# A change to a kernel

A Trainium2 kernel in raw Bass. Each change is traced through the code before it is run; then its result is given, and at the end why.

## The inputs

From the reference program:

~~~python
kernel_name = 'mk_adj_resnorm_d2_adj_r2_100cc3'
~~~

The reference program's inputs, by name, type and shape:

~~~text
x: float32 [8, 1024, 64]
adj: float32 [1024, 1024]
L0_gnn_weight: float32 [320, 64]
L0_gnn_bias: float32 [64]
L1_gnn_Wh: float32 [8, 64, 128]
L1_gnn_bh: float32 [8, 128]
L1_gnn_W_out: float32 [1024, 64]
L1_gnn_b_out: float32 [64]
~~~

## The kernel

This version passes the check below. Parts that the changes do not touch are left out, as marked.

~~~python
from contextlib import ExitStack
import concourse.bass as bass
from concourse import mybir
P = 128
ALU = mybir.AluOpType
ACT = mybir.ActivationFunctionType
F32 = mybir.dt.float32
F32R = mybir.dt.float32r
I32 = mybir.dt.int32
AX_X = mybir.AxisListType.X
NEG_INF = -1e16
NEVER = 1e30
LOWEST = -3e38
SLOPE = 0.01
EPS = 1e-5
BANK = 512
class Job:
    def __init__(self, pair, odd, shift=0):
        n = odd + shift
        self.pair = pair + n // 2
        self.odd = n % 2
        self.at = (pair, odd)
    def back(self, n):
        return Job(self.at[0], self.at[1], -n)
    def count(self, each, plus=0):
        return self.pair * (2 * each) + (self.odd * each + plus)
def wait(eng, sem, value):
    if isinstance(value, int) and value <= 0:
        return
    eng.wait_ge(sem, value)
def program(nc, x, adj, w0, b0, wh, bh, wout, bout, out):
    B, N, C = x.shape
    H, _, D = wh.shape
    NT = N // P
    HT = NT // 2
    JOBS1 = B * H
    JOBS = JOBS1 + B
    assert 2 * C == P and D == P and N == 2 * BANK and H % 2 == 0 and B % 2 == 0
    with ExitStack() as ctx:
        def sb(name, shape, dt=F32, to=ctx):
            return to.enter_context(nc.sbuf_tensor(name, shape, dt))
        def sem(name):
            return ctx.enter_context(nc.semaphore(name))
        w_dram = nc.dram_tensor("w_scratch", [H, C, 2, D], F32, kind="Internal").ap()
        x1_dram = nc.dram_tensor("x1_scratch", [B, P, NT * C], F32, kind="Internal").ap()
# ... lines 46 to 58 left out
def prologue(nc, ctx, sem, env):
    x, adj, w0, b0, wh, bh, bout = (env[k] for k in ("x", "adj", "w0", "b0", "wh", "bh", "bout"))
    B, N, C, H, NT = (env[k] for k in ("B", "N", "C", "H", "NT"))
# ... lines 62 to 64 left out
    BC = B * C
    NP = B // 2
    assert B == NT and B == H
    with ExitStack() as tmp:
        def sb(name, shape, dt=F32):
            return tmp.enter_context(nc.sbuf_tensor(name, shape, dt))
        bank = tmp.enter_context(nc.psum_tensor("pro_psum", [P, 8, BANK], F32))
# ... lines 72 to 84 left out
        stat = sb("stat", [P, 2, 4, B])
# ... lines 86 to 139 left out
        def adj_banks(t):
            return bank[:, 2 * (t % 2):2 * (t % 2) + 2, :].rearrange("p a (j n) -> p (a j) n", n=P)
        def x1_banks(t):
            return bank[:, 4 + 2 * (t % 2):6 + 2 * (t % 2), :].rearrange("p a (b n) -> p (a b) n", n=P)
        def u_banks(t):
            return bank[:, 4 * (t % 2):4 * (t % 2) + 4, 0:4 * C].rearrange("p b (k n) -> p b k n", k=2)
        m_bank = bank[:, 6, :].rearrange("p (h k c) -> p h k c", k=2, c=C)
        @block.sync
        def _(sp):
# ... lines 149 to 151 left out
            for k, part in enumerate((w_hi, w_lo)):
                sp.dma_start(w_dram[:, :, k, :].rearrange("h c d -> c h d"), part.bitcast(F32)).then_inc(s_wst, 16)
            sp.wait_ge(s_wst, 32)
            for t in range(NT):
# ... lines 156 to 165 left out
        def _(act):
            for k in range(2):
                act.dma_start(wk[k * C:(k + 1) * C], w0.rearrange("(k c) o -> c k o", c=C)).then_inc(s_wk, 16)
            for b in range(B):
                act.dma_start(x0[:, :, b * C:(b + 1) * C],
                              x[b].rearrange("(t p) c -> p t c", p=P)).then_inc(s_x[b // 2], 16)
            act.dma_start(bias0[:], b0.rearrange("(a c) -> a c", a=1).broadcast_to([P, C])).then_inc(s_w, 16)
            act.dma_start(out_bias[:], bout.rearrange("(a c) -> a c", a=1).broadcast_to([P, C])).then_inc(s_w, 16)
            act.dma_start(w_rows, wh.rearrange("h c d -> c h d")).then_inc(s_w, 16)
            act.dma_start(bias_rows[:], bh).then_inc(s_w, 16)
# ... lines 176 to 201 left out
            def high_part(t):
                act.wait_ge(s_t1, t + 1)
                nc.scalar.activation(x_hi[:, :, t * P:(t + 1) * P], x1_banks(t), ACT.Copy).then_inc(s_hi, 1)
# ... lines 205 to 211 left out
        @block.gpsimd
        def _(pool):
            nc.gpsimd.memset(ident[:], 0.0)
            nc.gpsimd.memset(wbd[:], 0.0)
            nc.gpsimd.memset(sel[:], 0.0)
            nc.gpsimd.memset(half[:], -0.5).then_inc(s_blank, 1)
            pool.wait_ge(s_blank, 1)
            nc.gpsimd.affine_select(out=ident[:], in_=ident[:], compare_op=ALU.not_equal, fill=1.0, base=0,
                                    pattern=[[-1, P]], channel_multiplier=1).then_inc(s_id, 1)
            pool.wait_ge(s_w, 64)
            for t in range(NT):
                pool.wait_ge(s_ud, t + 1)
                nc.gpsimd.tensor_tensor(x0[:, t].rearrange("p (b c) -> p b c", b=B),
                                        x0[:, t].rearrange("p (b c) -> p b c", b=B),
                                        bias0[:].rearrange("p (a c) -> p a c", a=1).broadcast_to([P, B, C]),
                                        ALU.add).then_inc(s_own, 1)
            for t in range(NT):
                pool.wait_ge(s_sum, t + 1)
                nc.gpsimd.tensor_scalar(stat[:, t % 2, 1], stat[:, t % 2, 0], -1.0 / C, 0.0,
                                        ALU.mult, ALU.add).then_inc(s_lp, 1)
                pool.wait_ge(s_ssq, t + 1)
                nc.gpsimd.tensor_scalar(stat[:, t % 2, 3], stat[:, t % 2, 2], 1.0 / C, EPS,
                                        ALU.mult, ALU.add).then_inc(s_lp, 1)
                pool.wait_ge(s_lp, 3 * t + 2)
                nc.gpsimd.tensor_tensor(stat[:, t % 2, 3], stat[:, t % 2, 3], half[:], ALU.pow).then_inc(s_lp, 1)
        @block.vector
        def _(dve):
# ... lines 239 to 248 left out
            for k, part in enumerate(diagonal):
                nc.vector.tensor_tensor(wbd[part, 2, k, :], wk[part, 1, :], wk[part, 3, :], ALU.add).then_inc(s_wbd, 1)
                nc.vector.tensor_tensor(wbd[part, 1, k, :], wk[part, 2, :], wk[part, 4, :], ALU.add).then_inc(s_wbd, 1)
            dve.wait_ge(s_wbd, 4)
            for k, part in enumerate(diagonal):
# ... lines 254 to 256 left out
            for k, part in enumerate(diagonal):
                nc.vector.tensor_tensor(wbd[part, 1, k, :], wbd[part, 1, k, :], wbd[part, 1, k, :],
                                        ALU.add).then_inc(s_wbd, 1)
            for t in range(NT):
                dve.wait_ge(s_ahi, t + 1)
# ... lines 262 to 277 left out
            for t in range(NT):
                nc.vector.tensor_tensor(diag_tiles[:, t, :], graph[:, t, t * P:(t + 1) * P], ident[:],
                                        ALU.mult).then_inc(s_bad, 1)
            dve.wait_ge(s_bad, 2 * NT)
            nc.vector.reduce_sum(diag[:], diag_tiles, AX_X).then_inc(s_bad, 1)
# ... lines 283 to 289 left out
            def residual(t):
                dve.wait_ge(s_av, NT + t + 1)
                if t == 0:
                    dve.wait_ge(s_own, NT)
                nc.vector.tensor_tensor(resid[:, t % 2].rearrange("p b c -> p (b c)"), bank[:, t % 2, :], x0[:, t],
                                        ALU.add).then_inc(s_r, 1)
                dve.wait_ge(s_r, t + 1)
                nc.vector.reduce_sum(stat[:, t % 2, 0], resid[:, t % 2], AX_X).then_inc(s_sum, 1)
            def low_part(t):
                dve.wait_ge(s_hi, t + 1)
                nc.vector.tensor_tensor(x_lo[:, :, t * P:(t + 1) * P], x1_banks(t),
                                        x_hi[:, :, t * P:(t + 1) * P].bitcast(F32), ALU.subtract).then_inc(s_lo, 1)
            residual(0)
            for t in range(NT):
# ... lines 304 to 307 left out
                nc.vector.tensor_tensor(cen[:, k], resid[:, k],
                                        stat[:, k, 1].rearrange("p (b c) -> p b c", c=1).broadcast_to([P, B, C]),
                                        ALU.add).then_inc(s_cen, 1)
                if t >= 2:
                    low_part(t - 2)
# ... lines 313 to 320 left out
                dve.wait_ge(s_sq, t + 1)
                nc.vector.reduce_sum(stat[:, k, 2], sq[:, k], AX_X).then_inc(s_ssq, 1)
                if t + 1 < NT:
                    residual(t + 1)
# ... lines 325 to 330 left out
                nc.vector.tensor_tensor(x1[:, k], cen[:, k].rearrange("p b (k c) -> p b k c", k=1).broadcast_to([P, B, 2, C]),
                                        stat[:, k, 3].rearrange("p (b k c) -> p b k c", c=1, k=1).broadcast_to([P, B, 2, C]),
                                        ALU.mult).then_inc(s_x1, 1)
            low_part(NT - 1)
        @block.tensor
        def _(pe):
            pe.wait_ge(s_id, 1)
            for b in range(NP):
                for t in range(2 * b, 2 * b + 2):
# ... lines 340 to 342 left out
                    for j in range(NT):
                        last = nc.tensor.transpose(adj_banks(t)[:, j, :], graph[:, t, j * P:(j + 1) * P], ident[:])
                    last.then_inc(s_tr, 1)
                pe.wait_ge(s_x[b], 32)
                if b >= 2:
                    pe.wait_ge(s_xtc, b - 1)
                for t in range(NT):
                    last = nc.tensor.transpose(x1_banks(b)[:, t, :], x0[:, t, b * P:(b + 1) * P], ident[:])
                last.then_inc(s_xtr, 1)
            pe.wait_ge(s_wbd, 8)
            pe.wait_ge(s_xtc, NP)
            pe.wait_ge(s_alo, NT)
            for t in range(NT):
                if t >= 2:
                    pe.wait_ge(s_ud, t - 1)
                for b in range(NP):
                    last = nc.tensor.matmul(bank[:, 4 * (t % 2) + b, 0:4 * C], xt[:, b, t * P:(t + 1) * P],
                                            wbd[:, 0:2].rearrange("p k b c -> p (k b c)"), start=True, stop=True)
                last.then_inc(s_u, 1)
            pe.wait_ge(s_ud, NT)
            def adj_product(t, hi, lo, fresh):
                for j in range(NT):
# ... lines 365 to 375 left out
                    last = nc.tensor.matmul(bank[:, t % 2, :], adj_lo[:, j, cols], hi[:, j, :], start=False,
                                            stop=(j == NT - 1))
                last.then_inc(s_av, 1)
            for t in range(NT):
                if t >= 2:
# ... lines 381 to 386 left out
            def turn_x1(t):
                pe.wait_ge(s_x1, t + 1)
                if t >= 2:
                    pe.wait_ge(s_lo, t - 1)
                for b in range(B):
                    last = nc.tensor.transpose(x1_banks(t)[:, b, :], x1[:, t % 2, b].rearrange("p k c -> p (k c)"),
                                               ident[:])
                last.then_inc(s_t1, 1)
            for t in range(NT):
                if t >= 2:
                    pe.wait_ge(s_r, t - 1)
                adj_product(t, v_hi, v_lo, t == 0)
                if t == 0:
                    pe.wait_ge(s_wtc, 2)
                    for h in range(H):
                        wt = w_t[:, h].rearrange("p k c -> p (k c)")
                        last = nc.tensor.matmul(m_bank[:, h // 2, h % 2, :], wt, w_t[:, h, 0, :], start=True, stop=True)
                    last.then_inc(s_m, 1)
                    pe.wait_ge(s_bad, 2 * NT + 5)
                    nc.tensor.transpose(bank[0:1, 2, 0:P], bad[:, 3:4], ident[:]).then_inc(s_badt, 1)
# ... lines 407 to 410 left out
def attention(nc, ctx, sem, env):
    wout, out = (env[k] for k in ("wout", "out"))
    B, N, C, H, D, NT, HT, JOBS1, JOBS = (env[k] for k in ("B", "N", "C", "H", "D", "NT", "HT", "JOBS1", "JOBS"))
# ... lines 414 to 416 left out
    def sb(name, shape, dt=F32):
        return ctx.enter_context(nc.sbuf_tensor(name, shape, dt))
    def ps(name, shape):
        return ctx.enter_context(nc.psum_tensor(name, shape, F32))
# ... lines 421 to 445 left out
    fin, fin2 = (head_neg[:, k].rearrange("p (t c) -> p t c", c=C) for k in range(2))
    x1_b, y_out = (head_act[:, k].rearrange("p (t c) -> p t c", c=C) for k in range(2))
    h_now = m_table[:].rearrange("p h k c -> p (h k c)").bitcast(F32)
    stat = sb("fstat", [P, 4, NT])
    idle = sb("idle", [P, NT])
    consts = sb("consts", [P, 5, NT])
    s_scores = sem("scores_ready")
    s_gated = sem("gated_ready")
# ... lines 454 to 482 left out
    s_fin = sem("fin_ready")
    s_fd = sem("final_steps_dve")
    s_fs = sem("final_sums")
    s_fp = sem("final_steps_pool")
    s_m = sem("m_loaded")
    s_xr = [sem(f"x_rows_loaded{k}") for k in range(2)]
    s_wl = [sem(f"w_loaded{k}") for k in range(2)]
    s_x1 = sem("x1_b_loaded")
    s_store = sem("out_stored")
    s_consts = sem("consts_ready")
    s_gen = sem("general_dve")
    def kind(n):
        return 0 if n < 0 or n >= JOBS else 1 if n < JOBS1 else 2
    def run(eng, body):
        def one(n):
            body(Job(n // 2, n % 2), kind(n + 1), kind(n), kind(n - 1), kind(n - 2))
        for n in range(2):
            one(n)
        with eng.Fori(1, JOBS1 // 2 - 1) as pair:
            for odd in range(2):
                body(Job(pair, odd), 1, 1, 1, 1)
        for n in range(JOBS1 - 2, JOBS1 + 2):
            one(n)
        with eng.Fori(JOBS1 // 2 + 1, JOBS // 2 - 1) as pair:
            for odd in range(2):
                body(Job(pair, odd), 2, 2, 2, 2)
        for n in range(JOBS - 2, JOBS + 2):
            one(n)
    def pair_ahead(job):
        return job.odd == 0 and not (isinstance(job.pair, int) and job.pair >= JOBS1 // 2 - 1)
    def own_rows(job):
        return slice(job.odd * C, (job.odd + 1) * C)
    def batch(job, k):
        return job.pair // (H // 2) if k == 1 else (job.pair - JOBS1 // 2) * 2 + job.odd
    def head(job):
        return (job.pair % (H // 2)) * 2 + job.odd
    recip_dram = nc.dram_tensor("recip_scratch", [2, N], F32, kind="Internal").ap()
    block = ctx.enter_context(nc.Block())
    @block.sync
    def _(sp):
        def load_m(pair):
            sp.wait_ge(s_y, pair * 2)
            sp.dma_start(m_now[:].bitcast(F32),
                         m_table[:, pair % (H // 2)].bitcast(F32).rearrange("p k c -> p (k c)")).then_inc(s_m, 16)
        def move_low(job):
            sp.wait_ge(s_ylow, job.count(2, 2))
            other = slice((1 - job.odd) * C, (2 - job.odd) * C)
            sp.dma_start(y_parts[other, job.odd].bitcast(F32), y_raw[own_rows(job), :]).then_inc(s_ylo[job.odd], 16)
        def load_rows(job):
            wait(sp, s_mixed, job.count(2, -2))
            sp.dma_start(x_rows[:, job.odd], x1_dram[batch(job, 1)]).then_inc(s_xr[job.odd], 16)
        def load_weights(job):
            wait(sp, s_out1, job.count(1, -1))
            sp.dma_start(bias_now[:, job.odd], head_bias[:, head(job)]).then_inc(s_wl[job.odd], 16)
            for k in range(2):
                sp.dma_start(w_now[k * C:(k + 1) * C, job.odd].bitcast(F32), w_dram[head(job)]
                             ).then_inc(s_wl[job.odd], 16)
            sp.dma_start(wout_now[:, job.odd], wout.rearrange("(h d) c -> h d c", h=H)[head(job)]
                         ).then_inc(s_wl[job.odd], 16)
        def spread_recip(job, a):
            row = recip_dram[job.odd, a * BANK:(a + 1) * BANK]
            sp.wait_ge(s_recip, job.count(2, a + 1))
            with nc.allow_non_contiguous_dma(reason="512 numbers"):
                sp.dma_start(row.rearrange("(t p) -> p t", p=P), recip[:, job.odd, a * HT:(a + 1) * HT]
                             ).then_inc(s_rst, 16)
            sp.wait_ge(s_rst, job.count(32, 16 * a + 16))
            sp.dma_start(recip_b[:], row.rearrange("(k n) -> k n", k=1).broadcast_to([P, BANK])
                         ).then_inc(s_rbc[a], 16)
        def body(job, nxt, now, bef, bef2):
            if now == 1 and pair_ahead(job):
                load_m(job.pair + 1)
            if now == 1:
                load_rows(job)
            if bef:
                spread_recip(job.back(1), 0)
            if nxt == 1:
                move_low(job.back(-1))
            if now == 1:
                load_weights(job)
            if bef:
                spread_recip(job.back(1), 1)
            if bef2 == 2:
                j2 = job.back(2)
                b = batch(j2, 2)
                sp.wait_ge(s_fd, j2.count(5, 5 - 5 * JOBS1))
                sp.dma_start(out[b].rearrange("(t p) c -> p t c", p=P), y_out).then_inc(s_store, 16)
            if bef == 2:
                j1 = job.back(1)
                if isinstance(j1.pair, int) and j1.pair == JOBS1 // 2 and j1.odd == 0:
                    sp.wait_ge(s_out1, JOBS1)
                wait(sp, s_fd, j1.count(5, 0 - 5 * JOBS1))
                sp.dma_start(x1_b.rearrange("p t c -> p (t c)"), x1_dram[batch(j1, 2)]).then_inc(s_x1, 16)
        move_low(Job(0, 0))
        run(sp, body)
        sp.wait_ge(s_store, 16 * B)
    @block.tensor
    def _(pe):
        def y_product(pair, a):
            cols = slice(a * BANK, (a + 1) * BANK)
            b = pair // (H // 2)
            nc.tensor.matmul(small[:], m_now[:], x_hi[:, b, cols], start=True, stop=False)
            nc.tensor.matmul(small[:], m_now[:], x_lo[:, b, cols], start=False, stop=True).then_inc(s_y, 1)
        def h_product(job, a):
            b = batch(job, 2)
            pe.wait_ge(s_acc, b * H + H)
            nc.tensor.matmul(small[:], sel[:, a], h_acc[:, b], start=True, stop=True).then_inc(s_h, 1)
        def post_product(job, k, a):
            if k == 1:
                pe.wait_ge(s_nlo, job.count(2, a + 1))
                pe.wait_ge(s_wl[job.odd], job.pair * 64 + 64)
                nc.tensor.matmul(small[:], w_now[:, job.odd, 0], mixed_hi[:], start=True, stop=False)
                nc.tensor.matmul(small[:], w_now[:, job.odd, 0], mixed_lo[:], start=False, stop=False)
                nc.tensor.matmul(small[:], w_now[:, job.odd, 1], mixed_hi[:], start=False,
                                 stop=True).then_inc(s_post, 1)
            else:
                pe.wait_ge(s_norm, job.count(2, a + 1))
                for i in range(HT):
                    last = nc.tensor.matmul(small[:, i * C:(i + 1) * C], mixed_n[:, i * P:(i + 1) * P],
                                            dup[:], start=True, stop=True)
                last.then_inc(s_post, 1)
        def post_free(job, k, a):
            if k == 1:
                wait(pe, s_raw, job.count(2, a + 1))
            elif k == 2:
                pe.wait_ge(s_fin, job.count(2, a + 1 - 2 * JOBS1))
        def body(job, nxt, now, bef, bef2):
            j1, j2, jn = job.back(1), job.back(2), job.back(-1)
            def mix(t):
                a, pair = t // HT, t % HT
                if pair == 0:
                    pe.wait_ge(s_prob_t, j1.count(NT, a * HT + HT))
                    wait(pe, s_norm, j1.count(2, a))
                if t == 0:
                    if bef == 1:
                        pe.wait_ge(s_xr[j1.odd], j1.pair * 16 + 16)
                    else:
                        pe.wait_ge(s_hrc, j1.count(1, 1 - JOBS1))
                for e in range(2):
                    m = 2 * pair + e
                    last = nc.tensor.matmul(mixed[e * C:(e + 1) * C, :], x_rows[:, j1.odd, m * C:(m + 1) * C],
                                            prob_t[:, a, m, :], start=(pair == 0), stop=(pair == HT - 1))
                if pair == HT - 1:
                    last.then_inc(s_mixed, 1)
            for t in range(NT):
                if bef and t % HT == HT - 1:
                    mix(t)
                if now:
                    wait(pe, s_gated, job.count(NT, t - 1))
                    if t == 0 and now == 1:
                        pe.wait_ge(s_yhi, job.count(1, 1))
# ... lines 633 to 637 left out
                    for a in range(2):
                        cols = slice(a * BANK, (a + 1) * BANK)
                        lhs = y_parts[:, job.odd, t * P:(t + 1) * P]
                        nc.tensor.matmul(scores[:, t % 2, cols], lhs, x_hi[:, b, cols], start=True, stop=False)
                        last = nc.tensor.matmul(scores[:, t % 2, cols], lhs, x_lo[:, b, cols], start=False, stop=True)
                    last.then_inc(s_scores, 1)
                if bef and 0 < t % HT < HT - 1:
                    mix(t)
                if (t >= 3 and now) or (t < 3 and bef):
                    pe.wait_ge(s_prob, job.count(NT, t - 2))
                    wait(pe, s_prob_t, job.count(NT, t - 3))
                    for m in range(NT):
                        last = nc.tensor.transpose(turned[:, m, :], prob[:, (t - 3) % 4, m * P:(m + 1) * P], ident[:])
                    last.then_inc(s_turned, 1)
                if t == 1 and bef2:
                    post_free(j2, bef2, 0)
                    post_product(j2, bef2, 1)
                if t == 3 and bef2 == 1:
                    pe.wait_ge(s_act, j2.count(2, 2))
                    for a in range(2):
                        last = nc.tensor.matmul(small[a * C:(a + 1) * C, :], wout_now[:, j2.odd], head_act[:, a],
                                                start=True, stop=True)
                    last.then_inc(s_out1, 1)
                if t == 3 and now == 2:
                    if bef2 == 1:
# ... lines 663 to 665 left out
                    for i in range(HT):
                        last = nc.tensor.transpose(small[:, i * P:(i + 1) * P], h_now[:, i * P:(i + 1) * P], ident[:])
                    last.then_inc(s_hrow, 1)
                if t == (4 if nxt == 2 else 5) and bef2 == 1:
                    pe.wait_ge(s_acc, j2.count(1, 1))
# ... lines 671 to 676 left out
                if t in (4, 5) and nxt == 2:
                    if t == 4 and now == 2:
                        pe.wait_ge(s_hrc, job.count(1, 1 - JOBS1))
                    wait(pe, s_hhi, jn.count(2, t - 4 - 2 * JOBS1))
                    h_product(jn, t - 4)
                if t == 7 and bef:
# ... lines 683 to 698 left out
    def _(act):
        def y_copy(pair, a):
            act.wait_ge(s_y, pair * 2 + (a + 1))
            nc.scalar.activation(y_raw[:, a * BANK:(a + 1) * BANK], small[:], ACT.Copy).then_inc(s_yraw, 1)
        def y_high(job):
            rows = own_rows(job)
            act.wait_ge(s_yraw, job.pair * 2 + 2)
            nc.scalar.activation(y_parts[rows, job.odd], y_raw[rows, :], ACT.Copy).then_inc(s_yhi, 1)
        def h_high(job, a):
            cols = slice(a * BANK, (a + 1) * BANK)
            act.wait_ge(s_h, job.count(2, a + 1 - 2 * JOBS1))
            wait(act, s_hrow, job.count(1, -JOBS1))
            rows = slice(a * C, (a + 1) * C)
            nc.scalar.activation(h_now[rows, :], small[rows, :], ACT.Copy)
            nc.scalar.activation(y_parts[:, job.odd, cols], small[:], ACT.Copy)
            if isinstance(job.pair, int) and job.pair == JOBS1 // 2 and job.odd == 0:
                act.wait_ge(s_ylo[1], JOBS1 // 2 * 16)
            wait(act, s_hlo, job.count(2, a - 1 - 2 * JOBS1))
            nc.scalar.activation(y_raw[:, cols], small[:], ACT.Copy).then_inc(s_hhi, 1)
        def mixed_high(job, a):
            act.wait_ge(s_norm, job.count(2, a + 1))
            wait(act, s_post, job.count(2, a))
            nc.scalar.activation(mixed_hi[:], mixed_n[:], ACT.Copy).then_inc(s_nhi, 1)
        def head_out(job, a):
            act.wait_ge(s_post, job.count(2, a + 1))
            wait(act, s_out1, job.count(1, 0))
            nc.scalar.activation(head_act[:, a], small[:], ACT.Relu, bias=bias_now[:, job.odd, 0:1], scale=1.0)
            nc.scalar.activation(head_neg[:, a], small[:], ACT.Relu, bias=bias_now[:, job.odd, 1:2],
                                 scale=-SLOPE).then_inc(s_raw, 1)
        def body(job, nxt, now, bef, bef2):
            j1, j2, jn = job.back(1), job.back(2), job.back(-1)
            for t in range(NT):
                if (t >= 1 and now) or (t < 1 and bef):
                    act.wait_ge(s_shift, job.count(NT, t))
                    wait(act, s_turned, job.count(NT, t - 4))
                    k = (t - 1) % NT
                    nc.scalar.activation(prob[:, k % 4], gated[:, k % 2], ACT.Exp, bias=neg_max[:, k:k + 1],
                                         scale=1.0).then_inc(s_exp, 1)
                if (t >= 3 and now) or (t < 3 and bef):
                    k = (t - 3) % NT
                    act.wait_ge(s_turned, job.count(NT, t - 2))
                    if k % HT == 0:
                        wait(act, s_mixed, (job if t >= 3 else j1).count(2, k // HT - 1))
                    nc.scalar.activation(prob_t[:, k // HT, :, (k % HT) * P:(k % HT + 1) * P], turned[:],
                                         ACT.Copy).then_inc(s_prob_t, 1)
                if t == 1 and bef2 == 1:
                    head_out(j2, 1)
                if t == 3 and now == 2:
                    act.wait_ge(s_hrow, job.count(1, 1 - JOBS1))
                    act.wait_ge(s_mixed, job.count(2, -2))
                    nc.scalar.activation(x_rows[:, job.odd].rearrange("p (a i c) -> p i a c", a=2, c=C),
                                         small[:].rearrange("p (i a c) -> p i a c", a=2, c=C),
                                         ACT.Copy).then_inc(s_hrc, 1)
                if t == 0 and bef2 == 1:
                    mixed_high(j2, 1)
                if t == 4 and bef == 1:
                    mixed_high(j1, 0)
                if t in (5, 6) and now == 1 and pair_ahead(job):
                    if t == 5:
                        act.wait_ge(s_ylo[1], job.pair * 16 + 16)
                    y_copy(job.pair + 1, t - 5)
                if t == 1 and nxt == 1:
                    y_high(jn)
                if t in (4, 5) and nxt == 2:
                    h_high(jn, t - 4)
                if t == 7 and bef == 1:
                    head_out(j1, 0)
        for a in range(2):
            y_copy(0, a)
        y_high(Job(0, 0))
        run(act, body)
    @block.gpsimd
    def _(pool):
        nc.gpsimd.memset(h_acc[:], 0.0).then_inc(s_zero, 1)
        for k, value in enumerate((-1.0, -0.5, -1.0 / C, 1.0 / C, EPS)):
            nc.gpsimd.memset(consts[:, k], value).then_inc(s_consts, 1)
        pool.wait_ge(s_consts, 5)
        def y_low(job, a, shifts, acts):
            rows, cols = own_rows(job), slice(a * BANK, (a + 1) * BANK)
            pool.wait_ge(s_yhi, job.count(1, 1))
            wait(pool, s_shift, shifts)
            wait(pool, s_act, acts)
            nc.gpsimd.tensor_tensor(y_raw[rows, cols], y_raw[rows, cols], y_parts[rows, job.odd, cols].bitcast(F32),
                                    ALU.subtract).then_inc(s_ylow, 1)
            pool.wait_ge(s_ylow, job.count(2, a + 1))
        def h_low(job, a, shifts):
            cols = slice(a * BANK, (a + 1) * BANK)
            pool.wait_ge(s_hsp, job.count(4, 2 * a + 2 - 4 * JOBS1))
            pool.wait_ge(s_shift, shifts)
            nc.gpsimd.tensor_tensor(y_parts[C:P, job.odd, cols], y_raw[C:P, cols],
                                    y_parts[C:P, job.odd, cols].bitcast(F32), ALU.subtract).then_inc(s_hlo, 1)
            pool.wait_ge(s_hlo, job.count(2, a + 1 - 2 * JOBS1))
        def mixed_low(job, a):
            pool.wait_ge(s_nhi, job.count(2, a + 1))
            nc.gpsimd.tensor_tensor(mixed_lo[:], mixed_n[:], mixed_hi[:].bitcast(F32), ALU.subtract).then_inc(s_nlo, 1)
        def leaky(job, a):
            pool.wait_ge(s_raw, job.count(2, a + 1))
            nc.gpsimd.tensor_tensor(head_act[:, a], head_act[:, a], head_neg[:, a], ALU.subtract).then_inc(s_act, 1)
        def body(job, nxt, now, bef, bef2):
            j1, j2, jn = job.back(1), job.back(2), job.back(-1)
            for t in range(NT):
                if now:
                    pool.wait_ge(s_gated, job.count(NT, t + 1))
                    nc.gpsimd.tensor_tensor(neg_max[:, t:t + 1], row_max[:, t:t + 1], consts[:, 0, 0:1], ALU.mult)
                    nc.gpsimd.tensor_scalar(mask_at[:, t:t + 1], row_max[:, t:t + 1], 0.0, NEVER, ALU.is_le,
                                            ALU.mult).then_inc(s_shift, 1)
                if t == 0 and bef2 == 1:
                    mixed_low(j2, 1)
                if t == 2 and bef2 == 1:
                    leaky(j2, 1)
                if t in (2, 3) and nxt == 1:
                    y_low(jn, t - 2, job.count(NT, t + 1), j2.count(2, 2))
                if t in (4, 5) and nxt == 2:
                    h_low(jn, t - 4, job.count(NT, t + 1))
                if t == 4 and bef == 1:
                    mixed_low(j1, 0)
                if t == 7 and bef == 1:
                    leaky(j1, 0)
                if bef2 == 2 and t == 3:
                    pool.wait_ge(s_fs, j2.count(2, 1 - 2 * JOBS1))
                    nc.gpsimd.tensor_tensor(stat[:, 1], stat[:, 0], consts[:, 2], ALU.mult).then_inc(s_fp, 1)
                if bef2 == 2 and t == 4:
                    pool.wait_ge(s_fs, j2.count(2, 2 - 2 * JOBS1))
                    nc.gpsimd.tensor_tensor(stat[:, 3], stat[:, 2], consts[:, 3], ALU.mult).then_inc(s_fp, 1)
                    pool.wait_ge(s_fp, j2.count(4, 2 - 4 * JOBS1))
                    nc.gpsimd.tensor_tensor(stat[:, 3], stat[:, 3], consts[:, 4], ALU.add).then_inc(s_fp, 1)
                    pool.wait_ge(s_fp, j2.count(4, 3 - 4 * JOBS1))
                    nc.gpsimd.tensor_tensor(stat[:, 3], stat[:, 3], consts[:, 1], ALU.pow).then_inc(s_fp, 1)
        for a in range(2):
            y_low(Job(0, 0), a, 0, 0)
        run(pool, body)
    @block.vector
    def _(dve):
        def h_parts(job, a):
            cols = slice(a * BANK, (a + 1) * BANK)
            dve.wait_ge(s_hhi, job.count(2, a + 1 - 2 * JOBS1))
            nc.vector.tensor_scalar(x_hi[:, batch(job, 2), cols], y_parts[:, job.odd, cols].bitcast(F32), 1.0, None,
                                    ALU.mult).then_inc(s_hsp, 1)
            nc.vector.tensor_tensor(x_lo[:, batch(job, 2), cols], y_raw[:, cols],
                                    y_parts[:, job.odd, cols].bitcast(F32), ALU.subtract).then_inc(s_hsp, 1)
        def reciprocals(job, a):
            dve.wait_ge(s_prob, job.count(NT, a * HT + HT))
            cols = slice(a * HT, (a + 1) * HT)
            nc.vector.reciprocal(recip[:, job.odd, cols], row_sum[:, job.odd, cols]).then_inc(s_recip, 1)
        def normalise(job, a):
            dve.wait_ge(s_mixed, job.count(2, a + 1))
            dve.wait_ge(s_rbc[a], job.count(16, 16))
            wait(dve, s_post, job.count(2, a))
            nc.vector.tensor_tensor(mixed_n[:], mixed[:], recip_b[:], ALU.mult).then_inc(s_norm, 1)
        def accumulate(job):
            dve.wait_ge(s_out1, job.count(1, 1))
            wait(dve, s_acc, job.count(1, 0))
            b = batch(job, 1)
            nc.vector.tensor_tensor(h_acc[:, b], small[:], h_acc[:, b], ALU.add).then_inc(s_acc, 1)
        def final_rows(job, a):
            dve.wait_ge(s_post, job.count(2, a + 1))
            if isinstance(job.pair, int):
                wait(dve, s_fd, job.count(5, 1 - 5 * JOBS1 - 5))
            else:
                dve.wait_ge(s_gated, job.count(NT, 2 * NT))
            nc.vector.tensor_tensor(fin[:, a * HT:(a + 1) * HT, :],
                                    small[:, 0:HT * C].rearrange("p (t c) -> p t c", c=C),
                                    out_bias[:].rearrange("p (a c) -> p a c", a=1).broadcast_to([P, HT, C]),
                                    ALU.add).then_inc(s_fin, 1)
        def spread(row):
            return row.rearrange("p (t c) -> p t c", c=1).broadcast_to([P, NT, C])
        def final_steps(job, part):
            n = job.count(1, -JOBS1)
            if part == 0:
                dve.wait_ge(s_fin, n * 2 + 2)
                wait(dve, s_fd, n * 5)
                nc.vector.scalar_tensor_tensor(out=fin2, in0=fin, scalar=SLOPE, in1=fin, op0=ALU.mult,
                                               op1=ALU.max).then_inc(s_fd, 1)
                dve.wait_ge(s_fd, n * 5 + 1)
                dve.wait_ge(s_x1, n * 16 + 16)
                nc.vector.tensor_tensor(fin2, fin2, x1_b, ALU.add).then_inc(s_fd, 1)
                dve.wait_ge(s_fd, n * 5 + 2)
                nc.vector.reduce_sum(stat[:, 0], fin2, AX_X).then_inc(s_fs, 1)
            elif part == 1:
                dve.wait_ge(s_fp, n * 4 + 1)
                dve.wait_ge(s_fs, n * 2 + 1)
                nc.vector.tensor_tensor(fin2, fin2, spread(stat[:, 1]), ALU.add).then_inc(s_fd, 1)
                dve.wait_ge(s_fd, n * 5 + 3)
                wait(dve, s_store, n * 16)
                nc.vector.tensor_tensor(y_out, fin2, fin2, ALU.mult).then_inc(s_fd, 1)
                dve.wait_ge(s_fd, n * 5 + 4)
                nc.vector.reduce_sum(stat[:, 2], y_out, AX_X).then_inc(s_fs, 1)
            else:
                dve.wait_ge(s_fp, n * 4 + 4)
                dve.wait_ge(s_fs, n * 2 + 2)
                nc.vector.tensor_tensor(y_out, fin2, spread(stat[:, 3]), ALU.mult).then_inc(s_fd, 1)
        def pipeline(general_graph):
            def body(job, nxt, now, bef, bef2):
                j1, j2, jn = job.back(1), job.back(2), job.back(-1)
                for t in range(NT):
                    if t == 1 and bef:
                        reciprocals(j1, 0)
                    if t == 5 and bef:
                        reciprocals(j1, 1)
                    if (t >= 2 and now) or (t < 2 and bef):
                        k = (t - 2) % NT
                        dve.wait_ge(s_exp, job.count(NT, t - 1))
                        nc.vector.scalar_tensor_tensor(
                            out=prob[:, k % 4], in0=gated[:, k % 2], scalar=mask_at[:, k:k + 1], in1=prob[:, k % 4],
                            op0=ALU.not_equal, op1=ALU.mult,
                            accum_out=row_sum[:, (job if t >= 2 else j1).odd, k:k + 1]).then_inc(s_prob, 1)
                    if t == 0 and bef2:
                        normalise(j2, 1)
                    if t == 0 and bef2 == 2:
                        final_rows(j2, 0)
                    if t == 2 and bef2 == 2:
                        final_rows(j2, 1)
                    if t == 3 and bef2 == 2:
                        final_steps(j2, 0)
                    if t == (4 if nxt == 2 else 5) and bef2 == 1:
                        accumulate(j2)
                    if t == 4 and bef:
                        normalise(j1, 0)
                    if t == 4 and bef2 == 2:
                        final_steps(j2, 1)
                    if t in (5, 6) and nxt == 2:
                        h_parts(jn, t - 5)
                    if t == 6 and bef2 == 2:
                        final_steps(j2, 2)
                    if now:
                        n = job.count(2 * NT, 2 * t)
                        dve.wait_ge(s_scores, job.count(NT, t + 1))
                        wait(dve, s_prob, job.count(NT, t - 1))
                        nc.vector.memset(idle[:, t:t + 1], 0.0)
                        ins = nc.vector.tensor_tensor_reduce(
                            out=gated[:, t % 2], in0=scores[:, t % 2], in1=graph[:, t], scale=1.0, scalar=LOWEST,
                            op0=ALU.mult, op1=ALU.max, accum_out=row_max[:, t:t + 1])
                        if not general_graph:
                            ins.then_inc(s_gated, 1)
                        else:
                            ins.then_inc(s_gen, 1)
                            dve.wait_ge(s_gen, n + 1)
                            zeros = prob[:, t % 4]
                            nc.vector.tensor_scalar(zeros, gated[:, t % 2], 0.0, NEG_INF, ALU.is_equal,
                                                    ALU.mult).then_inc(s_gen, 1)
                            dve.wait_ge(s_gen, n + 2)
                            nc.vector.memset(idle[:, t:t + 1], 0.0)
                            nc.vector.tensor_tensor_reduce(
                                out=gated[:, t % 2], in0=gated[:, t % 2], in1=zeros, scale=1.0, scalar=LOWEST,
                                op0=ALU.add, op1=ALU.max, accum_out=row_max[:, t:t + 1]).then_inc(s_gated, 1)
            run(dve, body)
        dve.wait_ge(s_zero, 1)
        flag = dve.value_load(general[0:1, 0:1], min_val=0, max_val=1)
        with dve.If(flag == 0):
            pipeline(False)
        with dve.Else():
            pipeline(True)
_INS = ['x', 'adj', 'L0_gnn_weight', 'L0_gnn_bias', 'L1_gnn_Wh', 'L1_gnn_bh', 'L1_gnn_W_out', 'L1_gnn_b_out']
def kernel(**inputs):
# ... lines 953 to 955 left out
    from concourse.bass_utils import run_bass_kernel_spmd as _run
    nc = _bacc.Bacc("TRN2", target_bir_lowering=False, num_devices=1)
    arrays, args = {}, []
    for name in _INS:
        a = _np.ascontiguousarray(inputs[name])
        arrays[f"in_{name}"] = a
        args.append(nc.dram_tensor(f"in_{name}", a.shape, _mybir.dt.from_np(a.dtype), kind="ExternalInput").ap())
    args.append(nc.dram_tensor("out_0", inputs['x'].shape, _mybir.dt.float32, kind="ExternalOutput").ap())
    program(nc, *args)
    r = _run(nc, [arrays], core_ids=[0])
    return r.results[0]["out_0"]
~~~

## The check

Each version is built for the chip and then run in the instruction-level simulator with its race detector on. The run must end, and the outputs must be finite and agree with the reference within bounds. A version can fail by a data race, a semaphore race, a deadlock, NaN or inf, wrong values, a read of memory that it has not written, or a refusal by the build. The simulator fills memory that was never written with NaN and refuses most reads of bytes that still belong to an earlier tile.

## Change 1, to the kernel above

~~~diff
--- before.py
+++ after.py
@@ -514,6 +514,8 @@
         return slice(job.odd * C, (job.odd + 1) * C)
     def batch(job, k):
         return job.pair // (H // 2) if k == 1 else (job.pair - JOBS1 // 2) * 2 + job.odd
+    def spread(row):
+        return row.rearrange("p (t c) -> p t c", c=1).broadcast_to([P, NT, C])
     def head(job):
         return (job.pair % (H // 2)) * 2 + job.odd
     recip_dram = nc.dram_tensor("recip_scratch", [2, N], F32, kind="Internal").ap()
@@ -564,13 +566,13 @@
             if bef2 == 2:
                 j2 = job.back(2)
                 b = batch(j2, 2)
-                sp.wait_ge(s_fd, j2.count(5, 5 - 5 * JOBS1))
+                sp.wait_ge(s_fp, j2.count(5, 5 - 5 * JOBS1))
                 sp.dma_start(out[b].rearrange("(t p) c -> p t c", p=P), y_out).then_inc(s_store, 16)
             if bef == 2:
                 j1 = job.back(1)
                 if isinstance(j1.pair, int) and j1.pair == JOBS1 // 2 and j1.odd == 0:
                     sp.wait_ge(s_out1, JOBS1)
-                wait(sp, s_fd, j1.count(5, 0 - 5 * JOBS1))
+                wait(sp, s_fp, j1.count(5, 0 - 5 * JOBS1))
                 sp.dma_start(x1_b.rearrange("p t c -> p (t c)"), x1_dram[batch(j1, 2)]).then_inc(s_x1, 16)
         move_low(Job(0, 0))
         run(sp, body)
@@ -794,9 +796,25 @@
         def leaky(job, a):
             pool.wait_ge(s_raw, job.count(2, a + 1))
             nc.gpsimd.tensor_tensor(head_act[:, a], head_act[:, a], head_neg[:, a], ALU.subtract).then_inc(s_act, 1)
+        def final_step(job, last):
+            n = job.count(1, -JOBS1)
+            if not last:
+                pool.wait_ge(s_fs, n * 2 + 1)
+                nc.gpsimd.tensor_tensor(stat[:, 1], stat[:, 0], consts[:, 2], ALU.mult).then_inc(s_fp, 1)
+            else:
+                pool.wait_ge(s_fs, n * 2 + 2)
+                nc.gpsimd.tensor_tensor(stat[:, 3], stat[:, 2], consts[:, 3], ALU.mult).then_inc(s_fp, 1)
+                pool.wait_ge(s_fp, n * 5 + 2)
+                nc.gpsimd.tensor_tensor(stat[:, 3], stat[:, 3], consts[:, 4], ALU.add).then_inc(s_fp, 1)
+                pool.wait_ge(s_fp, n * 5 + 3)
+                nc.gpsimd.tensor_tensor(stat[:, 3], stat[:, 3], consts[:, 1], ALU.pow).then_inc(s_fp, 1)
+                pool.wait_ge(s_fp, n * 5 + 4)
+                nc.gpsimd.tensor_tensor(y_out, fin2, spread(stat[:, 3]), ALU.mult).then_inc(s_fp, 1)
         def body(job, nxt, now, bef, bef2):
             j1, j2, jn = job.back(1), job.back(2), job.back(-1)
             for t in range(NT):
+                if bef2 == 2 and t == 4:
+                    final_step(j2, False)
                 if now:
                     pool.wait_ge(s_gated, job.count(NT, t + 1))
                     nc.gpsimd.tensor_tensor(neg_max[:, t:t + 1], row_max[:, t:t + 1], consts[:, 0, 0:1], ALU.mult)
@@ -814,16 +832,8 @@
                     mixed_low(j1, 0)
                 if t == 7 and bef == 1:
                     leaky(j1, 0)
-                if bef2 == 2 and t == 3:
-                    pool.wait_ge(s_fs, j2.count(2, 1 - 2 * JOBS1))
-                    nc.gpsimd.tensor_tensor(stat[:, 1], stat[:, 0], consts[:, 2], ALU.mult).then_inc(s_fp, 1)
-                if bef2 == 2 and t == 4:
-                    pool.wait_ge(s_fs, j2.count(2, 2 - 2 * JOBS1))
-                    nc.gpsimd.tensor_tensor(stat[:, 3], stat[:, 2], consts[:, 3], ALU.mult).then_inc(s_fp, 1)
-                    pool.wait_ge(s_fp, j2.count(4, 2 - 4 * JOBS1))
-                    nc.gpsimd.tensor_tensor(stat[:, 3], stat[:, 3], consts[:, 4], ALU.add).then_inc(s_fp, 1)
-                    pool.wait_ge(s_fp, j2.count(4, 3 - 4 * JOBS1))
-                    nc.gpsimd.tensor_tensor(stat[:, 3], stat[:, 3], consts[:, 1], ALU.pow).then_inc(s_fp, 1)
+                if bef2 == 2 and t == 6:
+                    final_step(j2, True)
         for a in range(2):
             y_low(Job(0, 0), a, 0, 0)
         run(pool, body)
@@ -853,40 +863,35 @@
         def final_rows(job, a):
             dve.wait_ge(s_post, job.count(2, a + 1))
             if isinstance(job.pair, int):
-                wait(dve, s_fd, job.count(5, 1 - 5 * JOBS1 - 5))
+                wait(dve, s_fd, job.count(4, 1 - 4 * JOBS1 - 4))
             else:
                 dve.wait_ge(s_gated, job.count(NT, 2 * NT))
             nc.vector.tensor_tensor(fin[:, a * HT:(a + 1) * HT, :],
                                     small[:, 0:HT * C].rearrange("p (t c) -> p t c", c=C),
                                     out_bias[:].rearrange("p (a c) -> p a c", a=1).broadcast_to([P, HT, C]),
                                     ALU.add).then_inc(s_fin, 1)
-        def spread(row):
-            return row.rearrange("p (t c) -> p t c", c=1).broadcast_to([P, NT, C])
-        def final_steps(job, part):
+        def final_step(job, part):
             n = job.count(1, -JOBS1)
             if part == 0:
                 dve.wait_ge(s_fin, n * 2 + 2)
-                wait(dve, s_fd, n * 5)
+                wait(dve, s_fp, n * 5)
                 nc.vector.scalar_tensor_tensor(out=fin2, in0=fin, scalar=SLOPE, in1=fin, op0=ALU.mult,
                                                op1=ALU.max).then_inc(s_fd, 1)
-                dve.wait_ge(s_fd, n * 5 + 1)
+                dve.wait_ge(s_fd, n * 4 + 1)
                 dve.wait_ge(s_x1, n * 16 + 16)
                 nc.vector.tensor_tensor(fin2, fin2, x1_b, ALU.add).then_inc(s_fd, 1)
-                dve.wait_ge(s_fd, n * 5 + 2)
+            elif part == 1:
+                dve.wait_ge(s_fd, n * 4 + 2)
                 nc.vector.reduce_sum(stat[:, 0], fin2, AX_X).then_inc(s_fs, 1)
-            elif part == 1:
-                dve.wait_ge(s_fp, n * 4 + 1)
-                dve.wait_ge(s_fs, n * 2 + 1)
+            elif part == 2:
+                dve.wait_ge(s_fp, n * 5 + 1)
                 nc.vector.tensor_tensor(fin2, fin2, spread(stat[:, 1]), ALU.add).then_inc(s_fd, 1)
-                dve.wait_ge(s_fd, n * 5 + 3)
+            else:
+                dve.wait_ge(s_fd, n * 4 + 3)
                 wait(dve, s_store, n * 16)
                 nc.vector.tensor_tensor(y_out, fin2, fin2, ALU.mult).then_inc(s_fd, 1)
-                dve.wait_ge(s_fd, n * 5 + 4)
+                dve.wait_ge(s_fd, n * 4 + 4)
                 nc.vector.reduce_sum(stat[:, 2], y_out, AX_X).then_inc(s_fs, 1)
-            else:
-                dve.wait_ge(s_fp, n * 4 + 4)
-                dve.wait_ge(s_fs, n * 2 + 2)
-                nc.vector.tensor_tensor(y_out, fin2, spread(stat[:, 3]), ALU.mult).then_inc(s_fd, 1)
         def pipeline(general_graph):
             def body(job, nxt, now, bef, bef2):
                 j1, j2, jn = job.back(1), job.back(2), job.back(-1)
@@ -908,18 +913,14 @@
                         final_rows(j2, 0)
                     if t == 2 and bef2 == 2:
                         final_rows(j2, 1)
-                    if t == 3 and bef2 == 2:
-                        final_steps(j2, 0)
+                    if t in (3, 4, 5, 6) and bef2 == 2:
+                        final_step(j2, t - 3)
                     if t == (4 if nxt == 2 else 5) and bef2 == 1:
                         accumulate(j2)
                     if t == 4 and bef:
                         normalise(j1, 0)
-                    if t == 4 and bef2 == 2:
-                        final_steps(j2, 1)
                     if t in (5, 6) and nxt == 2:
                         h_parts(jn, t - 5)
-                    if t == 6 and bef2 == 2:
-                        final_steps(j2, 2)
                     if now:
                         n = job.count(2 * NT, 2 * t)
                         dve.wait_ge(s_scores, job.count(NT, t + 1))
~~~

### Trace

1. Hunks in order.
   - `spread(row)` moves to the scope of `attention`.
   - The sync queue's store of `y_out` and load of `x1_b` wait on `s_fp` (5 per job) instead of `s_fd`.
   - Pool gains `final_step(job, last)`, called at the top of t=4 and the bottom of t=6. It touches `stat[:, 0..3]`, `fin2`, `y_out`, `s_fs` and `s_fp`. The old blocks at t=3 and t=4 go.
   - Vector: `final_rows` counts `s_fd` by 4. `final_steps` becomes `final_step` with parts 0 to 3 at t=3, 4, 5, 6, and the last multiply leaves for Pool.

2. Increment totals per final job. Vector `s_fd`: part 0 gives 2, part 2 gives 1, part 3 gives 1, so 4. `s_fs`: parts 1 and 3, so 2. Pool `s_fp`: 1 at t=4, then mult, add, pow and the final product, so 5. Each semaphore has a single incrementing engine. The waits match: `n * 4 + 1`, `+2`, `+3`, `+4` on `s_fd`, and `n * 5 + 1` to `+4` on `s_fp`. The old constants 4 for `s_fp` and 5 for `s_fd` are gone from every printed line.

3. Numbers for n=0.
   - Part 0: the wait for `s_fp` 0 is met at once; `s_fd` goes to 1, then 2.
   - Part 1 waits `s_fd` 2; `s_fs`=1. Pool waits 1; `s_fp`=1.
   - Part 2 waits `s_fp` 1; `s_fd`=3. Part 3 waits 3; `s_fd`=4, and after that wait the reduce gives `s_fs`=2.
   - Pool waits 2, and `s_fp` climbs 2, 3, 4, 5. The store waits `j2.count(5, 5 - 5 * JOBS1)` = 5.

   For n=3, a loop trip: part 0 waits 15, Pool's first step gives 16, the last gives 20, and the store waits 20. For n=7, the last (JOBS1=64, B=8): 35 to 40, `s_fd` 32, `s_fs` 16. The body with n=JOBS has `bef2`=2 and `now`=0, so the calls outside `if now` still run.

4. Does the new Pool read of `fin2` race with the Vector write? Before: `fin2` gets its last write in part 2 (`s_fd` 4n+3). Part 3 waits for that, and Pool's `s_fs` n*2+2 is raised after part 3's reduce, so the write is ordered first. After: part 0 of n+1 overwrites `fin2` behind `wait(dve, s_fp, n * 5)`, which for n+1 is 5n+5, Pool's completed product. Both sides are closed.

5. `y_out` has three parties. Vector writes the squares after `wait(dve, s_store, n * 16)`, so store n-1 has landed. The reduce reads them and raises `s_fs` 2n+2. Pool overwrites only after that, and the store follows `s_fp` 5n+5. Pool's own overwrite has no `s_store` wait, but it inherits part 3's through `s_fs`. Only one store is in flight, so the multiple of 16 is a full completion, as the Trainium skill requires in "DMA: Bandwidth & Descriptors".

6. Does the removed `s_fs` wait in the centring step leave an unprotected reader of `fin2`? Part 2 writes `fin2` in place after the reduce read it. It waits `s_fp` 5n+1. Pool raises that only after `pool.wait_ge(s_fs, n * 2 + 1)`, the reduce's completion. The order is transitive.

7. `stat` columns over successive jobs. `stat[:, 0]` and `stat[:, 2]` are rewritten by Vector after part 0 of n+1 saw `s_fp` 5n+5, past all Pool reads. `stat[:, 1]` is rewritten by Pool after `s_fs` 2(n+1)+1. That reduce sits behind `s_fd` 4(n+1)+2, hence behind part 2 of n, its reader. `stat[:, 3]` is now only Pool's; its rewrite at n+1 follows `s_fs` 2(n+1)+2, itself behind `s_fp` 5n+5. The Trainium skill's "GPSIMD Engine Reference" warns that consecutive Pool instructions are no barrier between cores; here every dependent step has an `s_fp` wait and stays in the same partitions.

8. `fin` and `x1_b`. `fin` of n+1 is written by `final_rows`. With integer `pair` the wait is `count(4, 1 - 4*JOBS1 - 4)`, which for final index n is 4(n-1)+1, the read of `fin` in part 0 of n-1. In the Fori branch Vector has itself already waited `s_fd` n*4+1 in the previous body's part 0, which also closes it. The `x1_b` load for j1 waits 5 times its index, after job n-1's part 0 add: later than needed, but safe.

9. Deadlock around t=4 and t=5? With `nxt`=2, Pool's `h_low(jn, 0)` at t=4 waits `s_hsp`, raised by Vector's `h_parts` at t=5, which stands behind part 2's wait for `s_fp` 5n+1. A Pool step placed after `h_low` would close a cycle. It stands at the top of t=4, before both the gating wait and `h_low`. It needs `s_fs` 2n+1 from Vector's t=4. Vector reaches that with `s_exp` 3, which needs `s_shift` 3 from Pool's t=2. No cycle.

10. t=5 and t=6. Pool's `h_low(jn, 1)` at t=5 waits for `h_parts(jn, 1)` at Vector's t=6, behind part 3. Part 3 needs `s_fd` 4n+3 and `s_store` 16n, the previous body's store, whose `s_fp` came from the previous Pool t=6. Vector's t=6 probability step needs `s_exp` 5, so `s_shift` 5 from Pool's t=4, issued before `h_low`. Pool's t=6 last step waits `s_fs` 2n+2, also from Vector's t=6. Its shift for t=6 is issued first, so ScalarE at t=7 proceeds. No cycle.

11. Sync queue. It holds the store until Pool's t=6, then issues the `x1_b` load, then the next body's `spread_recip(..., 0)`. The consumers are Vector's next t=3 (`s_x1`) and t=4 (`s_rbc[0]`). Pool's t=6 in the current body needs neither. `spread_recip(j1, 1)` precedes the store and needs only Vector's t=5. At n=0 the load wait is absent and `s_out1` JOBS1 guards the alias with `head_act`. At the end, `s_store` 16*B follows the eighth store.

12. Legality and names. `y_out`, `fin2` and `stat` are SBUF tiles; 8 x 64 = 512 elements match `head_act[:, 1]`. Pool `tensor_tensor` multiply with a zero-step last axis touches no PSUM. `spread` resolves from the enclosing function for both engines, and `spread_recip` is a different name. No allocation is added. The first `y_out` write moves from t=4 to t=6, later than the attention users of `head_act`. The PE lines left out cannot be checked for an `s_fd` or `s_fp` wait.

13. Weighing. No fault was found in the counts, reuse orders or wait graph. The riskiest new access is Pool's read of `fin2` with its write of `y_out`, closed by part 0's `wait(dve, s_fp, n * 5)` and the store's `s_fp` wait. The arithmetic is unchanged in kind, so values should agree. The forecast is a pass.

Verdict before the run: it passes the check (chance of passing: 92 in 100).

### Result

The version passed the check.

## Why change 1 passed

A near version deadlocked:

~~~text
DeadlockException: Deadlock detected!
simulate(): machine quiescent with 14 timeline(s) still parked — deadlock:
  Core 0: DVE waits for PL, PL waits for DVE.
  The program has branches, so an instruction said to be still to come may never run.
  Core 0: DVE is stuck at I-6075 (TensorTensor, kernel.py:886): final_steps_pool (Sem188) is 0 and must be >= 1. PL I-5129 (TensorTensor, kernel.py:803) would add 1, but comes 4 instructions after I-5111, where PL is stuck; 29 more instructions would add to it.
[cut]
~~~

From that version to this one:

~~~diff
--- before.py
+++ after.py
@@ -814,4 +814,6 @@
             j1, j2, jn = job.back(1), job.back(2), job.back(-1)
             for t in range(NT):
+                if bef2 == 2 and t == 4:
+                    final_step(j2, False)
                 if now:
                     pool.wait_ge(s_gated, job.count(NT, t + 1))
@@ -831,6 +833,6 @@
                 if t == 7 and bef == 1:
                     leaky(j1, 0)
-                if bef2 == 2 and t in (4, 6):
-                    final_step(j2, t == 6)
+                if bef2 == 2 and t == 6:
+                    final_step(j2, True)
         for a in range(2):
             y_low(Job(0, 0), a, 0, 0)
~~~

The easiest place to break is Pool's first statistics step. In a body with `nxt == 2`, Pool at t=4 runs `h_low(jn, 0)`, which waits on `s_hsp`. Vector raises `s_hsp` in `h_parts(jn, 0)` at t=5, but only after part 2, whose wait is `dve.wait_ge(s_fp, n * 5 + 1)`. Pool must therefore give that increment before it enters `h_low`. The call `final_step(j2, False)` at the top of t=4 does so. It needs only `s_fs` 2n+1, raised by part 1 at Vector's t=4.

The near version made the same call under `t in (4, 6)` at the bottom of the t body, after `h_low`. Its message shows DVE needing `final_steps_pool` at least 1 with the value 0, which is part 2 at n=0. It also shows PL I-5129, which would add 1, coming 4 instructions after the stuck I-5111. The printed part of the message does not say what I-5111 is or which semaphore it waits for. The code places it in `h_low(jn, 0)`: Pool's wait on `s_gated` at t=4 is met by Vector's t=4, and the wait on `s_hsp` is the next one that needs Vector's t=5. The deciding rule comes from the code: an increment queued behind a wait cannot help to satisfy that wait.

The moved product is ordered too. `fin2` and `y_out` are settled before Pool uses them through `s_fs` 2n+2. The next job's part 0 waits `s_fp` at its `n * 5`, and the store waits for the fifth increment.

The trace in hindsight. The forecast was right. Step 9 decided it: it stated that "A Pool step placed after `h_low` would close a cycle", which is what the near version's run shows for that placement. Recounting `s_fp` (5 per job), `s_fd` (4) and `s_fs` (2), with 40, 32 and 16 at the last job, agrees with the code. Step 12 left open the omitted PE lines, which might have held a wait on `s_fd` or `s_fp`. The pass settles that no such wait breaks this run. The warning about Q7 cores in step 7 is met by the printed `s_fp` waits; no run on a chip is shown.

To carry over. When a step of a chain that alternates between two engines is moved in one in-order queue, list the waits now ahead of its increment, and check that none depends on an instruction queued behind the consumer of that increment on the other engine.
